# A change to a kernel

A Trainium2 kernel in raw Bass. Each change is traced through the code before it is run; then its result is given, and at the end why.

## The inputs

From the reference program:

~~~python
kernel_name = 'mk_gps_d1_gnn_r8_09d5c0'
~~~

The reference program's inputs, by name, type and shape:

~~~text
x: float32 [12500, 256]
src: int32 [200000]
dst: int32 [200000]
L0_gnn_weight: float32 [256, 256]
L0_gnn_attn_l: float32 [4, 64]
L0_gnn_attn_r: float32 [4, 64]
L0_mix_Wq: float32 [256, 256]
L0_mix_Wkv: float32 [512, 256]
L0_mix_Wproj: float32 [256, 256]
L0_mix_bproj: float32 [256]
L0_ffn_gate_w: float32 [256, 8]
L0_ffn_gate_b: float32 [8]
L0_ffn_w1: float32 [8, 256, 1024]
L0_ffn_b1: float32 [8, 1024]
L0_ffn_w2: float32 [8, 1024, 256]
L0_ffn_b2: float32 [8, 256]
~~~

## The kernel

This version passes the check below. Parts that the changes do not touch are left out, as marked.

~~~python
import math
from contextlib import ExitStack
import concourse.bass as bass
from concourse import mybir
ALU = mybir.AluOpType
ACT = mybir.ActivationFunctionType
F32 = mybir.dt.float32
F32R = mybir.dt.float32r
BF16 = mybir.dt.bfloat16
I32 = mybir.dt.int32
AX = mybir.AxisListType
P = 128
# ... lines 13 to 28 left out
def gps_layer(nc, x, src, dst, gnn_w, attn_l, attn_r, wq, wkv, wproj, bproj,
              gate_w, gate_b, w1, b1, w2, b2, out):
    N, D = x.shape
    H, DH = attn_l.shape
    E, _, F = w1.shape
    QH = 8
    QD = D // QH
    KC = D // P
    T, J = 125, 4
    TS = T * J
    NS = N // TS
    assert NS * TS == N and NS % 2 == 1
    CAP = -(-5 * N // (4 * E))
# ... lines 42 to 49 left out
    MW = D + E
# ... lines 51 to 53 left out
    NB = E * ROWS // T3
    base = ExitStack()
# ... lines 56 to 59 left out
    def sem_in(stack, name):
        return stack.enter_context(nc.semaphore(name))
    def tok(t, s, w):
        return t[bass.ds(s * TS, TS), :].rearrange("(p j) w -> p j w", j=J)
# ... lines 64 to 68 left out
    with base:
        def sb(name, shape, dt=F32):
            return sb_in(base, name, shape, dt)
        ident = sb("ident", [P, P])
        mhalf = sb("mhalf", [P, J])
        x_sb = sb("x_sb", [T + 1, 2, J, MW])
        wv_t = sb("wv_t", [P, KC, D])
        wp_t = sb("wp_t", [P, KC, MW])
        g_sb = sb("g_sb", [P, KC, GW])
        gwc = sb("gwc", [P, KC, E])
        xl_all = sb("xl_all", [T, NS, J, E])
        row_at = sb("row_at", [T3, NB], I32)
        idx_all = sb("idx_all", [T, NS, 2, J], I32)
        gate_bc = sb("gate_bc", [T, E])
        eps2 = sb("eps2", [T, 1])
        desc = sb("desc", [T, J, E])
        tok_all = sb("tok_all", [T, NS * J])
# ... lines 86 to 92 stand in the diff
        ident_b = sb("ident_b", [T, T], BF16)
        before_b = sb("before_b", [T, T], BF16)
        ones_b = sb("ones_b", [T, T], BF16)
        base_b = sb("base_b", [1, J * E], BF16)
        prob = sb("prob", [T3, NB])
        s_pool_passed = sem_in(base, "s_pool_passed")
        s_dve_passed = sem_in(base, "s_dve_passed")
        s_act_passed = sem_in(base, "s_act_passed")
        s_first_in = sem_in(base, "s_first_in")
        late = ExitStack()
        q_all = sb_in(late, "q_all", [P, KC, N])
        with ExitStack() as ph, nc.Block() as block:
            def sb1(name, shape, dt=F32):
                return sb_in(ph, name, shape, dt)
            wqkvp = q_all[:, 0, N - 4 * KC * D:N].rearrange("p (n c i) -> p n c i", n=4, c=KC)
            attn_bc = q_all[:, 1, N - 2 * D:N].rearrange("p (n i) -> p n i", n=2)
            wprod = q_all[:, 1, N - 4 * D:N - 2 * D].rearrange("p (c i) -> p c i", c=KC)
            wg_raw = q_all[:, 1, N - 6 * D:N - 4 * D].rearrange("p (c i) -> p c i", c=KC)
            wg_t = q_all[:, 1, N - 8 * D:N - 6 * D].rearrange("p (c i) -> p c i", c=KC)
            whole = q_all[:, 1, N - 8 * D - P:N - 8 * D]
            same_d = q_all[:, 1, N - 8 * D - 2 * P:N - 8 * D - P]
            by_d = q_all[:, 1, N - 8 * D - 2 * P - DH:N - 8 * D - 2 * P]
            g_pair = q_all[:, 1, N - 9 * D - 2 * P - 2 * E:N - 9 * D - 2 * P]
            gate_in = q_all[:, 1, N - 10 * D - 2 * P - KC * E:N - 10 * D - 2 * P].rearrange("p (c e) -> p c e", c=KC)
# ... lines 117 to 129 left out
            xt_hi = sb1("xt_hi", [P, KC, TS], F32R)
            xt_lo = sb1("xt_lo", [P, KC, TS], F32R)
            eq = sb1("eq", [P, KC, TS])
# ... lines 133 to 138 left out
            psT = [ps_in(ph, f"psT{c}", [P, 512]) for c in range(KC)]
            psG = [ps_in(ph, f"psG{c}", [P, 512]) for c in range(KC)]
# ... lines 141 to 146 stand in the diff
            s_wgt = sem_in(ph, "s_wgt")
            s_std1 = sem_in(ph, "s_std1")
# ... lines 149 to 189 left out
            def _(sp):
# ... lines 191 to 219 left out
                with sp.Fori(1, (NS - 3) // 2) as i:
                    step(2 * i, 0, i, False, True)
                    step(2 * i + 1, 1, i, False, True)
                step(NS - 3, 0, (NS - 3) // 2, False, True)
                step(NS - 2, 1, 0, False, False)
                step(NS - 1, 0, 0, True, False)
                sp.wait_ge(tab_out[0], 48 * (NS // 2 + 1))
                sp.wait_ge(tab_out[1], 48 * (NS // 2))
                sp.wait_ge(s_later_in, 16 * (4 + 2 * J))
            @block.gpsimd
            def _(pool):
                nc.gpsimd.memset(ident[:, :], 0.0).then_inc(s_ident0, 1)
                pool.wait_ge(s_ident0, 1)
                nc.gpsimd.affine_select(out=ident[:, :], in_=ident[:, :], compare_op=ALU.not_equal, fill=1.0,
                                        base=0, pattern=[[-1, P]], channel_multiplier=1).then_inc(s_ident1, 1)
# ... lines 235 to 241 left out
                    pool.wait_ge(s_var_ready, s + 1)
                    nc.gpsimd.tensor_tensor(rstd[:, :], rstd[:, :], mhalf[0:T, :], ALU.pow).then_inc(s_rstd_ready, 1)
# ... lines 244 to 250 stand in the diff
                nc.gpsimd.memset(ones_b[:, :], 1.0)
                nc.gpsimd.memset(ones_f[:, :], 1.0)
                nc.gpsimd.memset(eps2[:, :], EPS)
                nc.gpsimd.memset(x_sb[:, :, :, D:MW], 0.0)
# ... lines 255 to 257 left out
                nc.gpsimd.affine_select(out=ident_x[:, :], in_=ident_x[:, :], compare_op=ALU.not_equal, fill=1.0,
                                        base=0, pattern=[[-1, T]], channel_multiplier=1).then_inc(s_later_set, 1)
                nc.gpsimd.affine_select(out=ident_b[:, :], in_=ident_b[:, :], compare_op=ALU.not_equal, fill=1.0,
                                        base=0, pattern=[[-1, T]], channel_multiplier=1)
                nc.gpsimd.affine_select(out=before_b[:, :], in_=before_b[:, :], compare_op=ALU.is_gt, fill=0.0,
                                        base=0, pattern=[[1, T]], channel_multiplier=-1)
                kept = keep[:, :].rearrange("p (e b) -> p e b", e=E)
                nc.gpsimd.affine_select(out=kept, in_=kept, compare_op=ALU.is_gt, fill=0.0,
                                        base=CAP, pattern=[[0, E], [-T3, NB // E]], channel_multiplier=-1)
                nc.gpsimd.iota(desc[:, :, :], [[0, J], [-1, E]], base=E, channel_multiplier=0,
                               allow_small_or_imprecise_dtypes=True)
                pool.wait_ge(s_later_set, 2)
                nc.gpsimd.affine_select(out=ident_x[:, :], in_=ident_x[:, :], compare_op=ALU.is_gt, fill=1.0,
                                        base=T, pattern=[[0, T]], channel_multiplier=-1)
                rstd_of(2)
                nc.gpsimd.iota(tok_all[:, :], [[TS, NS], [1, J]], base=1, channel_multiplier=J,
                               allow_small_or_imprecise_dtypes=True)
                nc.gpsimd.iota(ntok_all[:, :], [[-TS, NS], [-1, J]], base=-1, channel_multiplier=-J,
                               allow_small_or_imprecise_dtypes=True)
                nc.gpsimd.iota(upto[:, 0:T3], [[1, T3]], base=0, channel_multiplier=0,
                               allow_small_or_imprecise_dtypes=True)
                nc.gpsimd.iota(upto[:, T3:T3 + NB], [[P, E], [1, NB // E]], base=0, channel_multiplier=0,
                               allow_small_or_imprecise_dtypes=True)
# ... lines 281 to 291 stand in the diff
            def _(act):
                def xn_high(s, par):
                    act.wait_ge(s_xn_ready, s + 1)
                    act.activation(xn_hi[:, par, :, 0:D], xn[:, :, :], ACT.Copy).then_inc(s_xnhi_ready, 1)
                act.preload_act_table_set("natural_log_exp_and_others")
                def xt_high(s):
                    act.wait_ge(s_t_done, s + 1)
                    for c in range(KC):
                        act.activation(xt_hi[:, c, :], psT[c][:, 0:TS], ACT.Copy).then_inc(s_hit_done, 1)
# ... lines 301 to 303 left out
                for n, o in enumerate((wq_hi, wk_hi, wv_t, wp_t)):
                    act.wait_ge(s_w_t, n + 1)
                    act.activation(o[:, :, 0:D], psR[n][:, :].rearrange("p (c o) -> p c o", c=KC), ACT.Copy)\
                       .then_inc(s_wsplit, 1)
                act.wait_ge(s_prep_mm, 1)
                act.activation(wg_t, psG[1][:, :].rearrange("p (c o) -> p c o", c=KC), ACT.Copy).then_inc(s_wgt, 1)
                act.wait_ge(s_wa, 4)
                act.wait_ge(s_prep, 6)
                act.activation(wx_hi[:, :, :], wx_f[:, :, :], ACT.Copy).then_inc(s_wsplit, 1)
                def step(s, par, h, last):
                    if not (isinstance(s, int) and s == 0):
                        xt_high(s)
                    for c in range(KC):
                        act.wait_ge(s_q_mm, KC * s + c + 1)
                        act.wait_ge(s_q_done, KC * s)
                        act.activation(eq[:, c, :], psR[c][:, 0:TS], ACT.Exp).then_inc(s_eq_exp, 1)
# ... lines 320 to 324 left out
                    for n in range(2):
                        act.wait_ge(s_k_done, 2 * s + n + 1)
                        act.wait_ge(s_g_done, s)
                        act.activation(k_hi[:, 2 * n:2 * n + 2, :], kf[:, n, :, :], ACT.Copy).then_inc(s_khi_done, 1)
# ... lines 329 to 331 left out
                    for j in range(J):
# ... lines 333 to 337 left out
                        act.activation(tab_sb[:, par, j, :], psR[j][0:T, 0:XW], ACT.Copy).then_inc(s_tab_ready, 1)
                over_tiles(act, step, NS)
            @block.vector
            def _(dve):
# ... lines 342 to 355 left out
                def norm(s, par):
# ... lines 357 to 359 left out
                    nc.vector.scalar_tensor_tensor(std1[:, par, :], mv[:, :, 1], EPS, rstd[:, :], ALU.add, ALU.mult)\
                      .then_inc(s_std1, 1)
                    for j in range(J):
                        ins = nc.vector.tensor_scalar(xn[:, j, :], x_sb[0:T, par, j, 0:D], mv[:, j, 0:1],
                                                      rstd[:, j:j + 1], ALU.subtract, ALU.mult)
# ... lines 365 to 369 left out
                def x_logits(s, par):
                    dve.wait_ge(s_std1, s + 1)
                    dve.wait_ge(s_tab_ready, J * (s + 1))
                    nc.vector.tensor_tensor(xl_all[:, bass.ds(s, 1), :, :].rearrange("p a j e -> p (a j) e"),
                                            tab_sb[:, par, :, TW + H:XW], wide(std1[:, par, :], E), ALU.mult)\
                      .then_inc(s_xl_done, 1)
                dve.wait_ge(s_ident1, 1)
                nc.vector.tensor_reduce(by_d, ident[:, :].rearrange("p (a d) -> p d a", d=DH), axis=AX.X, op=ALU.add)\
# ... lines 378 to 382 left out
                def xt_low(s):
                    for c in range(KC):
                        dve.wait_ge(s_hit_done, KC * s + c + 1)
                        nc.vector.tensor_tensor(xt_lo[:, c, :], psT[c][:, 0:TS], xt_hi[:, c, :].bitcast(F32),
# ... lines 387 to 397 left out
                nc.vector.scalar_tensor_tensor(gwc[:, :, :], psG[0][:, 0:E].rearrange("p (a e) -> p a e", a=1)
                                               .broadcast_to([P, KC, E]), -1.0 / D, gate_in, ALU.mult, ALU.add)\
# ... lines 400 to 412 left out
                for n in range(2):
                    dve.wait_ge(s_wa, 2 * n)
                    nc.vector.tensor_tensor(wprod[:, :, :], wg_raw,
                                            attn_bc[:, n:n + 1, :].broadcast_to([P, KC, D]), ALU.mult).then_inc(s_wa, 1)
# ... lines 417 to 459 left out
                over_tiles(dve, step, NS)
                x_logits(NS - 1, 0)
                dve.wait_ge(s_g_done, NS)
# ... lines 463 to 465 left out
            def _(pe):
                pe.wait_ge(s_ident1, 1)
                def transposes(s):
# ... lines 469 to 471 left out
                    for c in range(KC):
                        for j in range(J):
                            ins = nc.tensor.transpose(psT[c][:, j * T:(j + 1) * T], xn[:, j, c * P:(c + 1) * P],
                                                      ident[0:T, 0:T])
# ... lines 476 to 478 left out
                for n in range(4):
                    for oc in range(KC):
                        for ic in range(KC):
                            ins = nc.tensor.transpose(psR[n][:, ic * D + oc * P:ic * D + oc * P + P],
                                                      wqkvp[:, n, oc, ic * P:ic * P + P], ident[:, :])
                    ins.then_inc(s_w_t, 1)
                for oc in range(KC):
                    for ic in range(KC):
                        nc.tensor.transpose(psG[1][:, oc * D + ic * P:oc * D + ic * P + P],
                                            wg_raw[:, ic, oc * P:oc * P + P], ident[:, :])
# ... lines 489 to 502 left out
                for ic in range(KC):
                    for oc in range(KC):
                        at = 32 + ic * H * E + oc * 2 * E
                        ins = nc.tensor.matmul(psG[0][:, at:at + 2 * E], wg_t[:, oc, ic * P:ic * P + P], g_pair,
                                               start=True, stop=True)
                ins.then_inc(s_prep_mm, 1)
                def step(s, par, h, last):
# ... lines 510 to 516 left out
                    for c in range(KC):
                        n = 0
                        for wgt, xt in ((wq_hi, xt_hi), (wq_lo, xt_hi), (wq_hi, xt_lo)):
                            for kc in range(KC):
                                ins = nc.tensor.matmul(psR[c][:, 0:TS], wgt[:, kc, c * P:(c + 1) * P], xt[:, kc, :],
# ... lines 522 to 526 left out
                    for j in range(J):
                        n = 0
                        for xt, wgt in ((xt_hi, wk_hi), (xt_hi, wk_lo), (xt_lo, wk_hi)):
                            for kc in range(KC):
                                ins = nc.tensor.matmul(psR[2 + j // 2][0:T, (j % 2) * D:(j % 2 + 1) * D],
                                                       xt[:, kc, j * T:(j + 1) * T], wgt[:, kc, :],
# ... lines 533 to 539 left out
                    for j in range(J):
# ... lines 541 to 545 left out
                        for xt, wgt in ((xt_hi, wx_hi), (xt_hi, wx_lo), (xt_lo, wx_hi)):
                            for kc in range(KC):
                                ins = nc.tensor.matmul(psR[j][0:T, 0:XW], xt[:, kc, j * T:(j + 1) * T], wgt[:, kc, :],
# ... lines 549 to 562 left out
                                                       stop=last and j == J - 1 and n == 2)
                    ins.then_inc(s_g_done, 1)
                over_tiles(pe, step, NS)
# ... lines 566 to 579 stand in the diff
            idx = sb2("idx", [T, 2, 2, J], I32)
            gx = sb2("gx", [T, 2, J, TW])
            gl = sb2("gl", [T, 2, J, H])
            q_cur = sb2("q_cur", [P, KC, TS])
            qp = sb2("qp", [P, KC, TS])
# ... lines 585 to 615 left out
            vacant = sb2("vacant", [T3, NB])
            psB = [ps_in(ph, f"psB{c}", [P, 512]) for c in range(KC)]
# ... lines 618 to 625 stand in the diff
            s_idx0 = sem_in(ph, "s_idx0")
            s_idx1 = sem_in(ph, "s_idx1")
# ... lines 628 to 639 left out
            s_ctx_done = sem_in(ph, "s_ctx_done")
            s_q_cur = sem_in(ph, "s_q_cur")
# ... lines 642 to 649 stand in the diff
            s_x2_ready = sem_in(ph, "s_x2_ready")
            s_xl = sem_in(ph, "s_xl")
# ... lines 652 to 672 left out
            def over_steps(eng, step):
                step(0, 0, 0, 4)
                step(1, 1, 0, 4)
                with eng.Fori(1, (NS - 5) // 2) as i:
                    step(2 * i, 0, i, 4)
                    step(2 * i + 1, 1, i, 4)
                for s in range(NS - 5, NS):
                    step(s, s % 2, s // 2, NS - 1 - s)
            @block.sync
            def _(sp):
                def first_expert():
                    sp.wait_ge(s_qp_done, KC * (NS - 3))
                    sp.wait_ge(s_q_cur, NS - 3)
                    w1_end, w2_end = KC * F, KC * F + NF * D
                    b2_end, b1_end = w2_end + E * D, w2_end + E * D + P
                    sp.dma_start(q_all[:, 0, 0:w1_end].rearrange("p (c f) -> p c f", c=KC),
                                 w1[0:1, :, :].rearrange("a (c p) f -> p (a c) f", p=P)).then_inc(s_first_in, 16)
                    sp.dma_start(q_all[:, 0, w1_end:w2_end].rearrange("p (c d) -> p c d", c=NF),
                                 w2[0:1, :, :].rearrange("a (c p) d -> p (a c) d", p=P)).then_inc(s_first_in, 16)
                    split_dma(sp, q_all[:, 0, w2_end:b2_end].rearrange("p (a n) -> p a n", a=1),
                              b2.rearrange("(a e) d -> a (e d)", a=1).partition_broadcast(T3), T3, s_first_in)
                    sp.dma_start(q_all[0:E * NF, 0, b2_end:b1_end], b1.rearrange("e (c p) -> (e c) p", p=P))\
# ... lines 695 to 697 left out
                def idx_of(s, par, n):
                    sp.wait_ge(gat[par], 32 * J * n)
                    sp.dma_start(idx[:, par, :, :], idx_all[:, bass.ds(s, 1), :, :].rearrange("p a n j -> p (a n) j"))\
# ... lines 701 to 704 left out
                def step(s, par, h, ahead):
                    sp.wait_ge(s_x2_ready, 2 * (s + 1))
                    split_dma(sp, tok(out, s, D), xd[:, par, :, :], T, x_out[par])
                    if ahead > 1:
                        sp.wait_ge(s_mix_mm, 2 * (s + 1))
                        load(s + 2, par)
                        if not (isinstance(s, int) and s + 3 >= NS):
                            idx_of(s + 3, 1 - par, h + par + 1)
                    if ahead == 1:
# ... lines 714 to 716 left out
                for par in range(2):
                    sp.wait_ge(x_out[par], 32 * (NS // 2 + (1 - par)))
            @block.gpsimd
            def _(pool):
                def gather(par, at):
                    for n, (to, of) in enumerate(((gl, table_l), (gx, table))):
                        for j in range(J):
                            pool.indirect_dma_start(out=to[:, par, j, :], out_offset=None, in_=of,
                                                    in_offset=bass.IndirectOffsetOnAxis(ap=at[:, n, j:j + 1], axis=0))\
# ... lines 726 to 728 left out
                def step(s, par, h, ahead):
                    if ahead > 1:
# ... lines 731 to 735 left out
                pool.wait_ge(s_qp_done, KC * (NS - 3))
                nc.gpsimd.memset(q_all[0:T3, 0, KC * F + NF * D + E * D + P:KC * F + NF * D + E * D + P + ST * J * D], 0.0)
            @block.scalar
            def _(act):
# ... lines 740 to 749 stand in the diff
                def hots(s, j):
                    act.activation(at_row[:, j, :], away[:, j, 0:T3], ACT.Relu, bias=1.0, scale=-1.0)\
                       .then_inc(s_at_ready, 1)
                    act.activation(at_block[:, j, 0, :], away[:, j, T3:T3 + NB], ACT.Relu,
                                   bias=tok_all[:, bass.ds(s * J + j, 1)], scale=ntok_all[:, bass.ds(s * J + j, 1)])\
                       .then_inc(s_at_ready, 1)
# ... lines 756 to 762 stand in the diff
                    act.activation(mix_w[:, c, :], psM[:, KC + c, 0:MW], ACT.Copy).then_inc(s_mixw_set, 1)
                def xl_of(s, par):
                    if isinstance(s, int) and s < 2:
                        act.wait_ge(s_bg_done, 2)
                    else:
                        act.wait_ge(s_mix_mm, 2 * (s - 1))
                    act.activation(x_sb[0:T, par, :, D:MW],
                                   xl_all[:, bass.ds(s, 1), :, :].rearrange("p a j e -> p (a j) e"), ACT.Copy)\
# ... lines 771 to 783 left out
                def one_hots(s):
# ... lines 785 to 787 left out
                    act.activation(nprb[:, :], prb[:, :], ACT.Copy, scale=-1.0).then_inc(s_away, 1)
# ... lines 789 to 810 left out
                               .then_inc(s_last_rows, 1)
                def step(s, par, h, ahead):
# ... lines 813 to 820 stand in the diff
                    if ahead > 3:
                        q_copy(s + 4)
                    if ahead > 1:
                        xl_of(s + 2, par)
                    if ahead > 0:
                        one_hots(s)
                    else:
                        last_rows(s)
                xl_of(0, 0)
# ... lines 830 to 836 stand in the diff
            def _(dve):
                nc.vector.memset(heads[:, :], 0.0)
                nc.vector.memset(seen[:, :], 0.0)
                nc.vector.memset(ksum[:, :, :], 0.0).then_inc(s_dve_setup, 1)
                dve.wait_ge(s_dve_setup, 1)
                for b in range(P // QD):
                    mine = slice(b * QD, (b + 1) * QD)
                    nc.vector.memset(heads[mine, mine], 1.0)
                    for c in range(KC):
                        h = c * (QH // KC) + b
                        ins = nc.vector.tensor_copy(ksum[mine, c, h:h + 1], g_sb[mine, c, D:D + 1])
                ins.then_inc(s_dve_setup, 1)
                for c in range(KC):
                    dve.wait_ge(s_ctx_mm, KC)
                    dve.wait_ge(s_dve_setup, 2)
# ... lines 852 to 860 stand in the diff
                    for c in range(KC):
                        dve.wait_ge(s_b_mm, KC * s + c + 1)
                        nc.vector.tensor_tensor(qp[:, c, :], psB[c][:, 0:TS], q_all[:, c, bass.ds(s * TS, TS)], ALU.mult)\
                          .then_inc(s_qp_done, 1)
                def att_scores(s, par, n):
                    dve.wait_ge(gat[par], 32 * J * n)
                    nc.vector.tensor_tensor(att[:, :, :], gl[:, par, :, :], gx[:, par, :, H * HW:TW], ALU.add)\
                      .then_inc(s_att, 1)
                    dve.wait_ge(s_att, NATT * s + 1)
                    nc.vector.scalar_tensor_tensor(att2[:, :, :], att[:, :, :], 0.01, att[:, :, :], ALU.mult, ALU.max)\
# ... lines 871 to 876 left out
                def att_sum(s, par):
# ... lines 878 to 882 left out
                    nc.vector.tensor_tensor(att2[:, :, :], att2[:, :, :], wide(ati[:, :], H), ALU.mult)\
                      .then_inc(s_att, 1)
                    dve.wait_ge(s_att, NATT * s + 7)
                    nc.vector.tensor_tensor(pr[:, :, :, :],
                                            gx[:, par, :, 0:H * HW].rearrange("p j (h w) -> p j h w", h=H),
                                            wide(att2[:, :, :], HW), ALU.mult).then_inc(s_pr, 1)
# ... lines 889 to 892 left out
                def rows_of(s, par, h):
                    dve.wait_ge(s_pr, NPR * (s + 1))
                    dve.wait_ge(x_out[par], 32 * h)
                    for n in range(2):
                        pair = slice(2 * n, 2 * n + 2)
                        dve.wait_ge(s_mix_mm, 2 * s + n + 1)
                        nc.vector.tensor_tensor(xd[:, par, pair, :].rearrange("p j (h d) -> p j h d", h=H),
                                                psM[0:T, pair, 0:D].rearrange("p j (h d) -> p j h d", h=H),
                                                pr4[:, pair, 0:DH].rearrange("p j (a d) -> p j a d", a=1)
                                                .broadcast_to([T, 2, H, DH]), ALU.add).then_inc(s_x2_ready, 1)
                    nc.vector.tensor_tensor(lg[:, :, :], psM[0:T, :, D:MW], pr4[:, :, DH:HW], ALU.add).then_inc(s_lg, 1)
# ... lines 904 to 911 left out
                def logits(s):
                    dve.wait_ge(s_std2, s + 1)
                    nc.vector.tensor_tensor(near[:, :], std[:, :], std[:, :], ALU.mult).then_inc(s_rstd2, 1)
                    dve.wait_ge(s_rstd2, 4 * s + 1)
                    nc.vector.scalar_tensor_tensor(near[:, :], mv[:, :, 1], EPS, near[:, :], ALU.add, ALU.mult)\
                      .then_inc(s_rstd2, 1)
                    dve.wait_ge(s_rstd2, 4 * s + 2)
                    nc.vector.tensor_scalar(near[:, :], near[:, :], -0.5, 1.5, ALU.mult, ALU.add).then_inc(s_rstd2, 1)
                    dve.wait_ge(s_rstd2, 4 * s + 3)
                    nc.vector.tensor_tensor(rstd[:, :], near[:, :], std[:, :], ALU.mult).then_inc(s_rstd2, 1)
                    dve.wait_ge(s_rstd2, 4 * s + 4)
                    dve.wait_ge(s_lg, NLG * s + 1)
                    nc.vector.tensor_tensor(lg[:, :, :], lg[:, :, :], wide(rstd[:, :], E), ALU.mult).then_inc(s_lg, 1)
# ... lines 925 to 927 left out
                def choose(s):
# ... lines 929 to 934 left out
                    nc.vector.tensor_tensor(eqm[:, :, :], eqm[:, :, :], desc[:, :, :], ALU.mult).then_inc(s_route, 1)
# ... lines 936 to 940 left out
                    with nc.allow_low_precision("sums of at most four ones"):
                        nc.vector.tensor_reduce(oh_sum[:, :], oh[:, :, :].rearrange("p j e -> p e j"), axis=AX.X, op=ALU.add)\
                          .then_inc(s_route, 1)
                def place(s):
                    dve.wait_ge(s_pos_mm, s + 1)
                    nc.vector.tensor_tensor(picked[:, :, :], pos_at, oh[:, :, :], ALU.mult).then_inc(s_route, 1)
# ... lines 947 to 951 left out
                    nc.vector.tensor_scalar(blk[:, :], slotf[:, :], 1.0 / T3, 0.5 / T3 - 0.5, ALU.mult, ALU.add)\
# ... lines 953 to 960 left out
                    nc.vector.scalar_tensor_tensor(row[:, :], blk[:, :], -float(T3), slotf[:, :], ALU.mult, ALU.add)\
                      .then_inc(s_place, 1)
                def step(s, par, h, ahead):
# ... lines 964 to 967 left out
                    elif ahead > 1:
                        den_of(s + 2)
                    if ahead > 0 and not first:
# ... lines 971 to 975 left out
                    if ahead > 0:
# ... lines 977 to 980 left out
                    if ahead > 0:
# ... lines 982 to 987 left out
                nc.vector.tensor_tensor(xl_all[:, :, :, :].rearrange("p s j e -> p (s j) e"),
                                        xl_all[:, :, :, :].rearrange("p s j e -> p (s j) e"),
                                        psP[0:T, 256:256 + E].rearrange("p (a e) -> p a e", a=1)
                                        .broadcast_to([T, NS * J, E]), ALU.add).then_inc(s_bg_done, 1)
# ... lines 992 to 995 left out
                dve.wait_ge(s_place, NPLACE * NS)
                dve.wait_ge(s_perm_mm, NS - 1)
                for j in range(J):
                    for n, v in enumerate((tok_all[:, (NS - 1) * J + j:(NS - 1) * J + j + 1], prb[:, j:j + 1])):
                        nc.vector.tensor_scalar(at_block[:, j, n, :], upto[:, T3:T3 + NB], blk[:, j:j + 1], v,
                                                ALU.is_equal, ALU.mult).then_inc(s_at_ready, 1)
                dve.wait_ge(s_perm_mm, NS)
                nc.vector.tensor_tensor(listed_f[:, :], psP[0:T3, 0:NB], keep[:, :], ALU.mult).then_inc(s_perm_set, 1)
                dve.wait_ge(s_perm_set, 1)
                nc.vector.tensor_scalar(vacant[:, :], listed_f[:, :], 0.0, BIG, ALU.is_equal, ALU.mult)\
# ... lines 1006 to 1010 left out
            def _(pe):
                for c in range(KC):
                    for fc in range(KC):
# ... lines 1014 to 1035 stand in the diff
                        ins = nc.tensor.matmul(psM[:, ec, 0:P], wv_t[:, cc, ec * P:(ec + 1) * P],
                                               gt_sb[:, cc, ec * P:(ec + 1) * P], start=cc == 0, stop=cc == KC - 1)
                    ins.then_inc(s_ctx_mm, 1)
                for c in range(KC):
                    ins = nc.tensor.matmul(psP[:, c * T:(c + 1) * T], b_row[0:1, c * P:(c + 1) * P], ones_f[0:1, 0:T],
# ... lines 1041 to 1047 stand in the diff
                      .then_inc(s_mixw_mm, 1)
                pe.wait_ge(s_bg_done, 1)
# ... lines 1050 to 1064 stand in the diff
                    pe.wait_ge(s_x2_ready, 2 * s)
                    if not (isinstance(s, int) and s == 0):
                        pe.wait_ge(s_lg, NLG * s - 2)
                    for j in range(J):
                        nc.tensor.matmul(psM[0:T, j, 0:MW], ident_x[:, :], x_sb[:, par, j, :], start=True, stop=False)
                def mix(s):
                    for kc in range(KC):
                        pe.wait_ge(s_qp_done, KC * s + kc + 1)
                        for j in range(J):
                            ins = nc.tensor.matmul(psM[0:T, j, 0:MW], qp[:, kc, j * T:(j + 1) * T], mix_w[:, kc, :],
                                                   start=False, stop=kc == KC - 1)
                            if kc == KC - 1 and j % 2:
# ... lines 1077 to 1083 stand in the diff
                                         oh[:, 0:J - k, :].rearrange("p j e -> p (j e)"), start=False, stop=False)
                    for w, c in ((ones_b, seen), (before_b, oh_sum)):
# ... lines 1086 to 1099 left out
                def step(s, par, h, ahead):
                    first = isinstance(s, int) and s == 0
                    if ahead > 0:
                        x_part(s + 1, 1 - par, h + par + 1)
# ... lines 1104 to 1112 stand in the diff
                    if ahead > 0:
                        mix(s + 1)
                    if ahead > 1:
                        den_spread(s + 2)
                den_spread(0)
                pe.wait_ge(s_mixw_set, KC)
# ... lines 1119 to 1127 stand in the diff
                listed(NS - 1, range(J), True)
        with ExitStack() as ph, nc.Block() as block:
            def sb3(name, shape, dt=F32):
                return sb_in(ph, name, shape, dt)
            space = q_all[:, :, :].rearrange("p c n -> p (c n)")
# ... lines 1133 to 1255 left out
            def _(pool):
                def gather(g, slot):
                    if isinstance(g, int) and g < ST:
                        at = row_at[:, J * g:J * (g + 1)]
                    else:
                        at = from_i[:, slot, :]
                        pool.wait_ge(s_o_ready, g - ST + 1)
                        nc.gpsimd.tensor_copy(at, row_at[:, bass.ds(J * g, J)]).then_inc(s_from, 1)
# ... lines 1264 to 1270 left out
                def scatter(n, par, used, end):
                    pool.wait_ge(sc[par], 16 * J * used)
                    nc.gpsimd.tensor_copy(to_i[:, par, :], row_at[:, bass.ds(J * (n - 1), J)]).then_inc(s_to, 1)
# ... lines 1274 to 1292 left out
                for pair in range(2):
                    pool.wait_ge(s_o_ready, NG + pair)
# ... lines 1295 to 1300 left out
            def _(act):
# ... lines 1302 to 1305 left out
                def split_w2(f, n):
                    loaded(act, n)
                    act.activation(w2_hi[:, f, :], w2_raw[:, f, :], ACT.Copy).then_inc(s_w2hi, 1)
# ... lines 1309 to 1319 left out
                def high_t(g, par):
                    act.wait_ge(s_t_done, g + 1)
                    for c in range(KC):
                        act.activation(xt_hi[:, par, c, :], psX[c][:, 0:TS3], ACT.Copy).then_inc(s_hit, 1)
# ... lines 1324 to 1327 left out
                act.activation(b1_sb[:, :], psY[0][0][:, 0:E * NF], ACT.Copy).then_inc(s_b1_set, 1)
# ... lines 1329 to 1336 left out
                def times_prob(n, pair):
# ... lines 1338 to 1341 left out
                    act.wait_ge(s_yb_done, 2 * (n - 1) + pair + 1)
# ... lines 1343 to 1345 left out
                def body(e, last):
                    for st in range(ST):
                        g, par = ST * e + st, st % 2
                        end = last and st == ST - 1
                        for f in range(NF):
# ... lines 1351 to 1355 left out
                            act.activation(h_hi[:, f % 4, :], psH[f % 2][:, 0:TS3], ACT.Relu,
                                           bias=b1_sb[:, bass.ds(e * NF + f, 1)]).then_inc(s_hhi_ready, 1)
                            act.activation(hf[:, f % 4, :], psH[f % 2][:, 0:TS3], ACT.Relu,
                                           bias=b1_sb[:, bass.ds(e * NF + f, 1)]).then_inc(s_hf_ready, 1)
# ... lines 1360 to 1381 left out
            def _(dve):
# ... lines 1383 to 1414 left out
                for j in range(J):
# ... lines 1416 to 1422 left out
                    nc.vector.scalar_tensor_tensor(nmr[:, j:j + 1], mv[:, j, 0:1], -1.0, rstd[:, j:j + 1],
                                                   ALU.mult, ALU.mult).then_inc(s_head_nmr, 1)
# ... lines 1425 to 1496 left out
                for pair in range(2):
                    half = slice(2 * pair, 2 * pair + 2)
                    dve.wait_ge(s_ys_done, 2 * (NG - 1) + pair + 1)
# ... lines 1500 to 1505 left out
                    dve.wait_ge(s_limits_done, 2 * (NG + pair))
# ... lines 1507 to 1509 left out
                    dve.wait_ge(s_yz_done, NG + pair)
                    dve.wait_ge(s_fin_done, NG + pair)
                    passed(dve, s_dve_passed)
                    nc.vector.copy_predicated(yc[:, half, :], fin[:, half, :], ys[:, half, :]).then_inc(s_yp_done, 1)
                    dve.wait_ge(s_yp_done, NG + pair)
# ... lines 1515 to 1517 left out
            def _(pe):
# ... lines 1519 to 1528 left out
                nc.tensor.transpose(psY[0][0][:, 0:E * NF], b1_rows[:, :], ident[0:E * NF, 0:E * NF]).then_inc(s_b1_t, 1)
# ... lines 1530 to 1600 left out
~~~

## The check

Each version is built for the chip and then run in the instruction-level simulator with its race detector on. The run must end, and the outputs must be finite and agree with the reference within bounds. A version can fail by a data race, a semaphore race, a deadlock, NaN or inf, wrong values, a read of memory that it has not written, or a refusal by the build. The simulator fills memory that was never written with NaN and refuses most reads of bytes that still belong to an earlier tile.

## Change 1, to the kernel above

~~~diff
--- before.py
+++ after.py
@@ -86,7 +86,8 @@
         ntok_all = sb("ntok_all", [T, NS * J])
         upto = sb("upto", [T, T3 + NB])
         keep = sb("keep", [T3, NB])
-        spread_at = sb("spread_at", [J * QH, J, KC, P])
+        HP = P // J
+        spread_at = sb("spread_at", [P, KC, P])
         ident_x = sb("ident_x", [T + 1, T])
         ones_f = sb("ones_f", [1, T])
         b_row = sb("b_row", [1, D])
@@ -141,6 +142,7 @@
             psR = [ps_in(ph, f"psR{c}", [P, 512]) for c in range(4)]
             s_later_in = sem_in(ph, "s_later_in")
             s_later_set = sem_in(ph, "s_later_set")
+            s_spread_set = sem_in(ph, "s_spread_set")
             s_prep_set = sem_in(ph, "s_prep_set")
             s_prep_mm = sem_in(ph, "s_prep_mm")
             s_prep = sem_in(ph, "s_prep")
@@ -244,7 +246,7 @@
                 nc.gpsimd.memset(mhalf[:, :], -0.5).then_inc(s_mhalf_set, 1)
                 pool.wait_ge(s_mhalf_set, 1)
                 rstd_of(0)
-                nc.gpsimd.memset(spread_at[:, :, :, :], 0.0)
+                nc.gpsimd.memset(spread_at[:, :, :], 0.0)
                 nc.gpsimd.memset(ident_x[:, :], 0.0)
                 nc.gpsimd.memset(ident_b[:, :], 0.0)
                 nc.gpsimd.memset(before_b[:, :], 1.0)
@@ -281,11 +283,13 @@
                 nc.gpsimd.iota(base_b[:, :], [[0, J], [P * T3, E]], base=0, channel_multiplier=0,
                                allow_small_or_imprecise_dtypes=True)
                 for j in range(J):
+                    pool.wait_ge(s_spread_set, j)
                     for c in range(KC):
-                        at = spread_at[:, j, c, :].rearrange("p (h d) -> p h d", d=QD)
-                        nc.gpsimd.affine_select(out=at, in_=at, compare_op=ALU.not_equal, fill=1.0,
-                                                base=-(j * QH + c * (QH // KC)),
-                                                pattern=[[-1, QH // KC], [0, QD]], channel_multiplier=1)
+                        at = spread_at[:, c, :].rearrange("p (h d) -> p h d", d=QD)
+                        ins = nc.gpsimd.affine_select(out=at, in_=at, compare_op=ALU.not_equal, fill=1.0,
+                                                      base=-(j * HP + c * (QH // KC)),
+                                                      pattern=[[-1, QH // KC], [0, QD]], channel_multiplier=1)
+                    ins.then_inc(s_spread_set, 1)
                 with pool.Fori(3, NS) as s:
                     rstd_of(s)
             @block.scalar
@@ -566,14 +570,12 @@
         with ExitStack() as ph, nc.Block() as block:
             def sb2(name, shape, dt=F32):
                 return sb_in(ph, name, shape, dt)
-            HJ = J * QH
             heads = sb2("heads", [P, P])
             gt_sb = sb2("gt_sb", [P, KC, D])
             ctx_t = sb2("ctx_t", [P, KC, P])
-            ksum = sb2("ksum", [P, KC, QH])
-            den = sb2("den", [T, HJ])
-            inv_den = sb2("inv_den", [T, HJ])
-            inv_t = sb2("inv_t", [HJ, T])
+            ksum = sb2("ksum", [P, KC, HP])
+            den = sb2("den", [P, T])
+            inv_den = sb2("inv_den", [P, T])
             mix_w = sb2("mix_w", [P, KC, MW])
             b_wide = sb2("b_wide", [P, KC, T])
             seen = sb2("seen", [T, E], BF16)
@@ -618,8 +620,7 @@
             psM = ps_in(ph, "psM", [P, J, 512])
             psD = ps_in(ph, "psD", [P, 512])
             psP = ps_in(ph, "psP", [P, 512])
-            den_at = psD[0:T, 0:HJ]
-            inv_at = psD[0:HJ, 64:64 + T]
+            den_at = psD[:, 0:T]
             pos_at = psD[0:T, 192:192 + J * E].rearrange("p (j e) -> p j e", j=J)
             s_x_in0 = sem_in(ph, "s_x_in0")
             s_x_in1 = sem_in(ph, "s_x_in1")
@@ -642,8 +643,6 @@
             s_d_mm = sem_in(ph, "s_d_mm")
             s_den_max = sem_in(ph, "s_den_max")
             s_den_inv = sem_in(ph, "s_den_inv")
-            s_inv_mm = sem_in(ph, "s_inv_mm")
-            s_inv_t = sem_in(ph, "s_inv_t")
             s_b_mm = sem_in(ph, "s_b_mm")
             s_qp_done = sem_in(ph, "s_qp_done")
             s_mix_mm = sem_in(ph, "s_mix_mm")
@@ -740,10 +739,6 @@
                 for c in range(KC):
                     act.wait_ge(s_gt_mm, KC)
                     act.activation(gt_sb[:, c, :], psB[c][:, 0:D], ACT.Copy).then_inc(s_gt_sb_done, 1)
-                def inverse_t(s):
-                    act.wait_ge(s_inv_mm, s + 1)
-                    act.wait_ge(s_b_mm, KC * s)
-                    act.activation(inv_t[:, :], inv_at, ACT.Copy).then_inc(s_inv_t, 1)
                 def q_copy(s):
                     act.wait_ge(s_d_mm, s)
                     act.activation(q_cur[:, :, :], q_all[:, :, bass.ds(s * TS, TS)], ACT.Copy).then_inc(s_q_cur, 1)
@@ -756,7 +751,6 @@
                     act.activation(at_block[:, j, 1, :], away[:, j, T3:T3 + NB], ACT.Relu, bias=prb[:, j:j + 1],
                                    scale=nprb[:, j:j + 1]).then_inc(s_at_ready, 1)
                 q_copy(0)
-                inverse_t(0)
                 q_copy(1)
                 for c in range(KC):
                     act.wait_ge(s_mixw_mm, KC)
@@ -813,8 +807,6 @@
                     root(s)
                     if not (isinstance(s, int) and s == 0):
                         hots(s - 1, J - 1)
-                    if ahead > 1:
-                        inverse_t(s + 2)
                     logit_exp(s)
                     if ahead > 0:
                         att_exp(s + 1)
@@ -830,7 +822,6 @@
                 xl_of(1, 1)
                 att_exp(0)
                 q_copy(2)
-                inverse_t(1)
                 q_copy(3)
                 over_steps(act, step)
             @block.vector
@@ -852,9 +843,9 @@
                     nc.vector.tensor_tensor(ctx_t[:, c, :], psM[:, c, 0:P], heads[:, :], ALU.mult).then_inc(s_ctx_done, 1)
                 def den_of(s):
                     dve.wait_ge(s_d_mm, s + 1)
-                    dve.wait_ge(s_inv_mm, s)
                     nc.vector.tensor_scalar(den[:, :], den_at, 1e-6, None, ALU.max).then_inc(s_den_max, 1)
                     dve.wait_ge(s_den_max, s + 1)
+                    dve.wait_ge(s_b_mm, KC * s)
                     nc.vector.reciprocal(inv_den[:, :], den[:, :]).then_inc(s_den_inv, 1)
                 def q_scaled(s):
                     dve.wait_ge(s_mix_mm, 2 * s)
@@ -1014,22 +1005,17 @@
                         ins = nc.tensor.transpose(psB[c][:, fc * P:(fc + 1) * P], g_sb[:, fc, c * P:(c + 1) * P],
                                                   ident[:, :])
                     ins.then_inc(s_gt_mm, 1)
-                def q_ksum(s, copied):
+                def q_ksum(s):
                     pe.wait_ge(s_den_max, s)
-                    pe.wait_ge(s_inv_t, copied)
                     pe.wait_ge(s_q_cur, s + 1)
                     if not (isinstance(s, int) and s < 4):
                         pe.wait_ge(s_route, NROUTE * (s - 4) + 8)
-                    n = 0
-                    for j in range(J):
-                        for c in range(KC):
-                            ins = nc.tensor.matmul(psD[0:T, j * QH:(j + 1) * QH], q_cur[:, c, j * T:(j + 1) * T],
-                                                   ksum[:, c, :], start=n == 0, stop=n == J * KC - 1)
-                            n += 1
+                    for c in range(KC):
+                        for j in range(J):
+                            ins = nc.tensor.matmul(psD[j * HP:(j + 1) * HP, 0:T], ksum[:, c, :],
+                                                   q_cur[:, c, j * T:(j + 1) * T],
+                                                   start=c == 0, stop=c == KC - 1)
                     ins.then_inc(s_d_mm, 1)
-                def inverse(s):
-                    pe.wait_ge(s_den_inv, s + 1)
-                    nc.tensor.transpose(inv_at, inv_den[:, :], ident[0:T, 0:T]).then_inc(s_inv_mm, 1)
                 pe.wait_ge(s_gt_sb_done, KC)
                 for ec in range(KC):
                     for cc in range(KC):
@@ -1041,7 +1027,7 @@
                                            start=True, stop=True)
                 ins.then_inc(s_bg_mm, 1)
                 pe.wait_ge(s_dve_setup, 2)
-                q_ksum(0, 0)
+                q_ksum(0)
                 pe.wait_ge(s_ctx_done, KC)
                 for fc in range(KC):
                     nc.tensor.matmul(psM[:, KC + fc, 0:MW], ctx_t[:, fc, :], wp_t[:, fc, :], start=True, stop=True)\
@@ -1050,15 +1036,16 @@
                 for c in range(KC):
                     ins = nc.tensor.matmul(psP[0:T, 256:256 + E], b_wide[:, c, :], gwc[:, c, :], start=c == 0, stop=c == KC - 1)
                 ins.then_inc(s_bg_mm, 1)
-                inverse(0)
                 def den_spread(s):
-                    pe.wait_ge(s_inv_t, s + 1)
+                    pe.wait_ge(s_den_inv, s + 1)
                     pe.wait_ge(s_qp_done, KC * s)
-                    for c in range(KC):
+                    for turn in range(KC):
                         for j in range(J):
-                            ins = nc.tensor.matmul(psB[c][:, j * T:(j + 1) * T], spread_at[:, j, c, :], inv_t[:, :],
-                                                   start=j == 0, stop=j == J - 1)
-                        ins.then_inc(s_b_mm, 1)
+                            c, rows = (j + turn) % KC, slice(j * HP, (j + 1) * HP)
+                            ins = nc.tensor.matmul(psB[c][:, j * T:(j + 1) * T], spread_at[rows, c, :], inv_den[rows, :],
+                                                   start=turn == 0 and j < KC, stop=turn == KC - 1 and j >= J - KC)
+                            if turn == KC - 1 and j >= J - KC:
+                                ins.then_inc(s_b_mm, 1)
                 def x_part(s, par, n):
                     pe.wait_ge(x_in[par], 32 * n)
                     pe.wait_ge(s_xl, s + 1)
@@ -1077,7 +1064,6 @@
                                 ins.then_inc(s_mix_mm, 1)
                 def positions(s, ahead):
                     pe.wait_ge(s_route, NROUTE * s + 7)
-                    pe.wait_ge(s_inv_t, s + 3 if ahead > 1 else NS)
                     nc.tensor.matmul(pos_at, ones_b[0:1, :], base_b[0:1, :], start=True, stop=False)
                     for k in range(1, J):
                         nc.tensor.matmul(psD[0:T, 192 + k * E:192 + J * E], ident_b[:, :],
@@ -1104,9 +1090,7 @@
                     if not first:
                         listed(s - 1, range(J - 1), False)
                     if ahead > 2:
-                        q_ksum(s + 3, s + 2)
-                    if ahead > 1:
-                        inverse(s + 2)
+                        q_ksum(s + 3)
                     if not first:
                         listed(s - 1, range(J - 1, J), False)
                     positions(s, ahead)
@@ -1119,9 +1103,8 @@
                 pe.wait_ge(s_ctx_done, KC)
                 x_part(0, 0, 1)
                 mix(0)
-                q_ksum(1, 1)
-                inverse(1)
-                q_ksum(2, 2)
+                q_ksum(1)
+                q_ksum(2)
                 den_spread(1)
                 pe.wait_ge(s_bg_done, 2)
                 over_steps(pe, step)
~~~

### Trace

1. The diff, hunk by hunk.
 - `spread_at` goes from [J*QH, J, KC, P] to [P, KC, P]; `HP = P // J` = 32 is new.
 - Semaphore `s_spread_set` is new in the first block.
 - The memset of `spread_at` loses a dimension.
 - The `affine_select` loop runs KC selects per j on one shared tile, base `-(j * HP + c * (QH // KC))`, with a wait and an increment per j.
 - `ksum` widens to HP columns; `den` and `inv_den` become [P, T]; `inv_t` goes.
 - `den_at` becomes `psD[:, 0:T]`; `inv_at` goes.
 - `s_inv_mm` and `s_inv_t` go.
 - ACT: `inverse_t` and its calls for 0, 1 and s + 2 go.
 - DVE: `den_of` drops its `s_inv_mm` wait and gains `s_b_mm >= KC * s` before the reciprocal.
 - PE: `q_ksum` writes `psD[j * HP:(j + 1) * HP, 0:T]`; `inverse` goes; `den_spread` uses 32-row operands and a (turn, j) loop over the `psB` banks; `positions` drops its `s_inv_t` wait; the calls follow.

2. Sizes. `psR[n][:, ic * D + oc * P:...]` must fit in 512 columns with D = KC·128, and `psB` (KC) + `psM` (4) + `psD` + `psP` fill eight banks. So KC = 2, D = 256, QD = 32, QH // KC = 4. TS = 500, T = 125, J = 4.

3. `spread_at` build. For (j, c) the select puts 1.0 where partition = 32j + 4c + h, h = 0..3, and keeps the rest. Successive j rewrite the same tile, and `pool.wait_ge(s_spread_set, j)` waits for all earlier rounds. Within a round, c = 0 and c = 1 touch disjoint slices. The final rows are 32j + 0..7, one per head. The waits 0, 1, 2, 3 are met by earlier rounds, so nothing blocks here.

4. Zero padding. `nc.vector.memset(ksum[:, :, :], 0.0)` covers all 32 columns, and heads 0..7 are then filled. Rows 8..31 of each block of `psD` are therefore 0, become 1e-6 under the max, and 1e6 after the reciprocal. `spread_at` is 0 there, so the products are finite zeros. No NaN arises.

5. `q_ksum` flags. With c = 0, j = 0..3 each set start in a separate quadrant of `psD`; with c = 1 each accumulates in its own quadrant. The Trainium skill's PSUM page says a `first_mm` clears bits in the bank only over the quadrants written, so these four groups do not clear one another. `positions` comes after both passes on PE and uses columns 192 and up.

6. Does the removed `s_inv_t` wait leave `positions(s)` free to write `psD` while DVE reads `den_at`? For ahead > 2, `q_ksum(s + 3)` waits `s_den_max >= s + 3`, so `den_of(s + 2)` has been read. At s = NS - 3 only `s_route` remains. `den_of(s + 2)` stands near the top of the DVE step, but the call of `choose` is left out, so that case is not decided here. The old wait gave no order against `den_of(s + 3)` either, since it covered only the inverse of s + 2.

7. Does the new `s_b_mm` wait deadlock? `den_of(0)` waits for 0. `den_of(1)` waits for 2, from `den_spread(0)`, which needs only `s_den_inv >= 1`. `den_of(2)` waits for 4, from `den_spread(1)`, which needs `s_den_inv >= 2` and `s_qp_done >= 2`. The latter is already required by `mix(0)`, which precedes `q_ksum(2)` on PE. From the printed lines no cycle appears in the start.

8. `den_spread` by hand, c = (j + turn) % 2:
 - turn 0: j0→bank `psB[0]` (start), j1→`psB[1]` (start), j2→`psB[0]`, j3→`psB[1]`.
 - turn 1: j0→`psB[1]`, j1→`psB[0]`, j2→`psB[1]` (stop, increment), j3→`psB[0]` (stop, increment).
 Each bank gets all four column blocks once, and only the first write per bank clears the bits; the other blocks find clear bits and overwrite. The values would be right once everything has finished.

9. Which increment means which bank? The first increment follows j2→`psB[1]`; the second follows j3→`psB[0]`. So bank 1 is announced first and bank 0 second. The old loop finished c = 0 first.
 The reader is unchanged: `dve.wait_ge(s_b_mm, KC * s + c + 1)` and then a read of `psB[c][:, 0:TS]`. For s = 0, c = 0 it waits for 1. That value is reached when `psB[1]` is complete, while the matmul j3→`psB[0][:, 375:500]` is still to come. The DVE read covers columns 0:500.

10. Does another wait on DVE cover it? In a middle trip, say s = 10, `den_of(12)` waits `s_b_mm >= 24`, which is all of `den_spread(11)`. If `q_scaled(11)` comes after it in the step, as seems likely, that trip is ordered. The call lines are left out.
 For tile 0 the cover would have to be `den_of(1)`, whose reciprocal waits for 2. But `den_of(1)` first needs `s_d_mm >= 2`, from `q_ksum(1)`. On PE that comes after `mix(0)`, which waits `s_qp_done >= 1` and 2, from `q_scaled(0)`. So `q_scaled(0)` must run before `den_of(1)`, and that cover cannot exist.

11. Any other cover for tile 0? After `den_spread(0)` PE runs `pe.wait_ge(s_mixw_set, KC)`, `pe.wait_ge(s_ctx_done, KC)`, `x_part(0, 0, 1)` and `mix(0)`. The printed body of `x_part` increments nothing, and `mix` increments `s_mix_mm` only after `s_qp_done`. `q_scaled(0)` itself waits `s_mix_mm >= 0`. Hence no signal from PE after the last matmul of `den_spread(0)`, other than its own `s_b_mm` increment to 2, can reach DVE before the c = 0 read.
 The read of `psB[0]` and the write of its block j = 3 are unordered. They share a bank and all quadrants, which the PSUM page names as a collision of two engines. The last tile is exposed too: no `den_of(NS)` follows `den_spread(NS - 1)`.

12. The row tiles. The four operands at rows 32j are different row tiles, and the PSUM page says that different row tiles may not write one bank at the same time, with nothing in hardware to hold them apart. The sequence of banks is 0, 1, 0, 1, 1, 0, 1, 0, so j0 and j2 share bank 0 one matmul apart, and j3 of turn 0 is followed directly by j0 of turn 1 in bank 1. That is a second hazard of the same kind on the chip; whether the simulator models it is not shown.

13. Weighing. The missing order in steps 9 to 11 exists on every schedule, at the first tile, and needs no left-out line. The row-tile hazard is possible, and the `positions` question stays open. The arithmetic and the zero padding hold. The forecast is a data race between the PE write of `psB[0]` columns 375:500 and the DVE read in `q_scaled(0)`, because the rotated loop completes the banks in the order 1, 0 while the waits count them as 0, 1.

Verdict before the run: it fails with a data race (chance of passing: 5 in 100).

### Result

The version failed with a data race.

~~~text
PsumBankConflict: PSUM bank conflict (core 0): PE WRITE(psB0) and the earlier PE WRITE(psB0) both use PSUM bank 0, partitions 0-31, and nothing orders them: the earlier instruction is PE instruction #2355 and engine PE is only synchronized with PE instructions through #2350. PSUM collision: two Tensor Engine matmuls from different row tiles (stationary operands at SBUF partitions 0 and 64, tiling mode 32x128) write the same PSUM bank quadrant (partitions 0-127 and 0-127) without ordering. The PE array runs different row tiles of one tiling mode concurrently; on trn2 this is NRT error 1004 (PSUM_COLLISION) at 4 or more fp32 columns per matmul and silently wrong sums at 1-2 columns.
Prior Instruction I-3568 :  PE Matmult wait:S[s_qp_done]>=0 out=[dt.float32@psB0_set:[[512, 128], [1, 125]]] in=[dt.float32@inv_den_set:[[125, 32], [1, 125]], dt.float32@spread_at_set:[[256, 32], [1, 128]]] start_tensor_calc=True stop_tensor_calc=False tile_size=(32, 128) tile_position=(0, 0) 
Current Instruction I-3570 :  PE Matmult out=[dt.float32@psB0_set+250:[[512, 128], [1, 125]]] in=[dt.float32@inv_den_set+8000:[[125, 32], [1, 125]], dt.float32@spread_at_set+16384:[[256, 32], [1, 128]]] start_tensor_calc=False stop_tensor_calc=False tile_size=(32, 128) tile_position=(64, 0) 
~~~

## Trying a fix

Step 12 names it: I-3568 is turn 0, j = 0 (row 0); I-3570 is j = 2 (row 64, column 250 = 2T), both in psB0. A PE wait must separate successive row tiles. Ending with c = 0, then c = 1, also mends step 9.

~~~diff
--- before.py
+++ after.py
@@ -645,4 +645,5 @@
             s_den_inv = sem_in(ph, "s_den_inv")
             s_b_mm = sem_in(ph, "s_b_mm")
+            s_b_part = sem_in(ph, "s_b_part")
             s_qp_done = sem_in(ph, "s_qp_done")
             s_mix_mm = sem_in(ph, "s_mix_mm")
@@ -1040,11 +1041,14 @@
                     pe.wait_ge(s_den_inv, s + 1)
                     pe.wait_ge(s_qp_done, KC * s)
-                    for turn in range(KC):
-                        for j in range(J):
-                            c, rows = (j + turn) % KC, slice(j * HP, (j + 1) * HP)
+                    for j in range(J):
+                        rows = slice(j * HP, (j + 1) * HP)
+                        pe.wait_ge(s_b_part, (J - 1) * s + j)
+                        for c in range(KC):
                             ins = nc.tensor.matmul(psB[c][:, j * T:(j + 1) * T], spread_at[rows, c, :], inv_den[rows, :],
-                                                   start=turn == 0 and j < KC, stop=turn == KC - 1 and j >= J - KC)
-                            if turn == KC - 1 and j >= J - KC:
+                                                   start=j == 0, stop=j == J - 1)
+                            if j == J - 1:
                                 ins.then_inc(s_b_mm, 1)
+                        if j < J - 1:
+                            ins.then_inc(s_b_part, 1)
                 def x_part(s, par, n):
                     pe.wait_ge(x_in[par], 32 * n)
~~~

Each row tile waits for the previous one's last matmul; three increments per call match (J - 1) * s + j. Across calls s_qp_done orders the banks, and s_b_mm now announces bank 0 before bank 1. The wait counts only earlier increments, so it cannot deadlock. What remains is what the first error hid: den is rewritten without the old s_inv_mm wait, and psD use in positions at the last tiles. A pass is likely. Chance of passing: 77 in 100.

The patched version passed the check.

The run confirms the patched program as a whole, though not on a chip; it did not test the bank order of step 9 alone. The patch cures the fault. It gives up the rotation over `turn` and any overlap of different row tiles. "A PE wait must separate successive row tiles" is too wide: only row tiles of one tiling mode writing one bank quadrant need a wait or an explicit drain. At j = 0 the new wait repeats what `s_qp_done` orders.

## Why change 1 failed

The rule comes from the skill's PSUM page: different row tiles of the PE array may not write one PSUM bank at the same time, and software must keep them apart. Before the change, every `spread_at[:, j, c, :]` started at partition 0 with 32 rows, so these matmuls shared one row tile. A chip would be harmed: the page reports error 1004 at four or more fp32 columns per matmul, and these have 125.

The trace in hindsight. The forecast of a data race was right, but its leading cause was not the reported one: step 13 put a PE write against the DVE read of `psB[0]` first. The reported pair stands in step 12.

Too weak, step 13: "The row-tile hazard is possible". It is certain in `den_spread(0)`, between its first and third matmul, before the blamed write, its eighth.

The result settles step 12's doubt: the checker models row tiles.

Steps 9 to 11 hold for tile 0: the increments follow bank 1, then bank 0. The failing run did not reach that pair. The patched version lacks it, since c = 0 increments before c = 1 and `q_scaled` reads in that order.

Steps 6 and 10, and step 11's remark on the last tile, rested partly on left-out lines.

To carry over. When a matmul loop is re-cut into operand slices at different start partitions, list the (row tile, PSUM bank) pair of each matmul in issue order, and check that no bank quadrant takes writes from two row tiles of one tiling mode without a wait or an explicit drain between them.
